# A change to a kernel

A Trainium2 kernel in Tile for eight cores. Each change is traced through the code before it is run; then its result is given, and at the end why.

## The inputs

From the reference program:

~~~python
kernel_name = 'mk_recurrent_d2_jaxref_r8_aeaab0'
~~~

The reference program's inputs, by name, type and shape, before any split over the cores:

~~~text
L0_attn_hidden_states: bfloat16 [2, 512, 256]
L0_attn_Wq: bfloat16 [256, 256]
L0_attn_Wk: bfloat16 [256, 64]
L0_attn_Wv: bfloat16 [256, 64]
L0_attn_Wo: bfloat16 [256, 256]
L0_ffn_w_gate_up: bfloat16 [2048, 256]
L0_ffn_w_down: bfloat16 [256, 1024]
L1_attn_W_in: bfloat16 [768, 256]
L1_attn_b_in: bfloat16 [768]
L1_attn_W_out: bfloat16 [256, 256]
L1_attn_b_out: bfloat16 [256]
L1_ffn_router_w: bfloat16 [256, 8]
L1_ffn_gate_w: bfloat16 [8, 256, 512]
L1_ffn_up_w: bfloat16 [8, 256, 512]
L1_ffn_down_w: bfloat16 [8, 512, 256]
~~~

## The kernel

This version passes the check below. Lines that stand in the diff are not repeated here, as marked.

~~~python
import numpy as np
import ml_dtypes
from concourse import mybir
import concourse.bass as bass
BF = mybir.dt.bfloat16
F32 = mybir.dt.float32
F16 = mybir.dt.float16
U32 = mybir.dt.uint32
# ... lines 9 to 14 stand in the diff
def _tables():
    f0 = 1.0 / THETA ** (np.arange(0, 8, 2, dtype=np.float32) / 8.0)
# ... lines 17 to 23 stand in the diff
    own = np.zeros((8, 128, 4 * 128 + 8), np.float32)
    for r in range(8):
        t = slice((r % 4) * 128, (r % 4) * 128 + 128)
        own[r, :, 0:128] = c1[t].T
        own[r, :, 128:256] = s1[t].T
        own[r, :, 256:384] = c1[t]
        own[r, :, 384:512] = s1[t]
        own[r, :, 512 + (r // 4) * 4: 516 + (r // 4) * 4] = 1.0
    cst = np.zeros((128, 128 + 8), np.float32)
    cst[:, 0:128] = np.eye(128)
    cst[:, 128:136] = np.arange(8)[None, :]
    bf = ml_dtypes.bfloat16
    return cs0, own.reshape(8 * 128, 520).astype(bf), cst.astype(bf)
def kernel(tc, ins, outs):
    nc = tc.nc
    V, A, G, T, S = nc.vector, nc.scalar, nc.gpsimd, nc.tensor, nc.sync
    cs0_np, own_np, cst_np = _tables()
    cs0_d = nc.inline_tensor(cs0_np, name="cs0_tab")
    own_d = nc.inline_tensor(own_np, name="own_tab")
    cst_d = nc.inline_tensor(cst_np, name="cst_tab")
# ... lines 44 to 75 stand in the diff
        for c in range(2):
            for g in (0, 1024):
# ... lines 78 to 95 stand in the diff
        for e in range(8):
# ... lines 97 to 351 stand in the diff
        qr = cp.tile([128, 2, 128], BF, name="qr")
# ... lines 353 to 399 stand in the diff
        V.tensor_tensor(out=fin[:], in0=yp[:], in1=g1[:], op=ALU.mult)
        res = cp.tile([128, 256], BF, name="res")
        V.tensor_tensor(out=res[:], in0=fin[:], in1=x1[:], op=ALU.add)
        every = cp.tile([128, 8, 256], BF, name="every")
        with tc.collective(replica_groups=[list(range(8))], shared_outs=[every[:]], sems=1) as cc:
            (recv,) = cc.sems
            inc = cc.remote_dma_broadcast_einops(every[:], res[:], remote_sem=recv, repeat="R p f -> S p R f")
            cc.wait_inc(recv, inc, acquire=[every[:]])
        S.dma_start(out=out.rearrange("b s d -> (b s) d").rearrange("(r p) f -> p r f", p=128), in_=every[:])
~~~

## The check

Each version is built for the chip and then run in the instruction-level simulator with its race detector on. The run must end, and the outputs must be finite and agree with the reference within bounds. A version can fail by a data race, a semaphore race, a deadlock, NaN or inf, wrong values, a read of memory that it has not written, or a refusal by the build. The simulator fills memory that was never written with NaN and refuses most reads of bytes that still belong to an earlier tile. Tile gives a tile its slot at its first write; tiles of one tag take their slots in the order in which the code first writes them, while other ready work may be reordered; a deadlock over slots is found when the kernel is built. The race detector takes semaphore waits and drains, with what follows from them, as order. Queue order serves between TensorE's matmuls and transposes, except in the row-tile case below; on another engine it does not order a compute instruction's write after an earlier compute instruction's read, whatever the distance. It also counts as data races, when nothing orders them, two engines on one PSUM bank and 32-partition quadrant, reads included; two matmuls from different row tiles of one tiling mode into one bank and quadrant; and two Pool instructions in which different Q7 cores both read or both write the same 16 partitions, the cores being counted from each operand's start partition. A wait on an engine's compute instruction covers its earlier compute instructions. Most reads of SBUF or PSUM bytes last written under another tensor's name are refused, padding included.

## Change 1, to the kernel above

~~~diff
--- before.py
+++ after.py
@@ -9,6 +9,7 @@
 ALU = mybir.AluOpType
 AX = mybir.AxisListType
 ACTF = mybir.ActivationFunctionType
+ENG = mybir.EngineType
 THETA = 10000.0
 def input_shard_spec():
     return {"L0_attn_hidden_states": ("core_a", None, None)}
@@ -17,7 +18,7 @@
     pos = np.arange(512, dtype=np.float32)
     ang = pos[:, None] * np.repeat(f0, 2)[None, :]
     sg8 = np.where(np.arange(8) % 2 == 0, -1.0, 1.0)[None, :]
-    cs0 = np.concatenate([np.cos(ang), np.sin(ang) * sg8], axis=1).astype(np.float32)
+    cs0 = np.concatenate([np.cos(ang), np.ones((512, 8)), np.sin(ang) * sg8], axis=1).astype(np.float32)
     f1 = 1.0 / THETA ** (np.arange(0, 128, 2, dtype=np.float32) / 128.0)
     a1 = pos[:, None] * np.repeat(f1, 2)[None, :]
     c1, s1 = np.cos(a1), np.sin(a1) * np.where(np.arange(128) % 2 == 0, -1.0, 1.0)[None, :]
@@ -44,32 +45,22 @@
     x = ins["L0_attn_hidden_states"][:, :, :].rearrange("b s d -> (b s) d")
     out = outs[0]
     with tc.sbuf_pool(name="c", bufs=1) as cp, tc.sbuf_pool(name="w", bufs=2) as wp, \
-            tc.psum_pool(name="ps", bufs=1) as pp:
-        def psS(shape, dt=F32, name="S"):
-            return pp.tile(shape, dt, name=name, tag="S", bufs=3)
-        def psT(shape, dt=F32, name="T"):
-            return pp.tile(shape, dt, name=name, tag="T", bufs=2)
-        def psM(shape, dt=F32, name="M"):
-            return pp.tile(shape, dt, name=name, tag="M", bufs=3)
-        pid = A.partition_id()
+            tc.psum_pool(name="ps", bufs=1) as pp, \
+            tc.manual_schedule(engines={ENG.PE, ENG.Activation, ENG.DVE, ENG.Pool, ENG.SP}):
+        bank = {"S": 3, "T": 2, "mp": 1, "gu": 1, "ops": 1}
+        def ps(tag, shape, dt=F32):
+            return pp.tile(shape, dt, name=tag, tag=tag, bufs=bank[tag])
         xb = cp.tile([128, 4, 256], BF, name="xb")
-        S.dma_start(out=xb[:], in_=x.rearrange("(a p) d -> p a d", p=128))
-        xo = cp.tile([128, 256], BF, name="xo")
-        A.dma_start(out=xo[:], in_=x[bass.ds((pid % 4) * 128, 128), :])
-        rpq = cp.tile([128, 16], F32, name="rpq")
-        A.dma_start(out=rpq[:], in_=cs0_d[bass.ds((pid % 4) * 128, 128), :])
-        own = cp.tile([128, 520], BF, name="own")
-        A.dma_start(out=own[:], in_=own_d[bass.ds(pid * 128, 128), :])
+        A.dma_start(out=xb[:], in_=x.rearrange("(a p) d -> p a d", p=128))
         xT = cp.tile([128, 2, 512], BF, name="xT")
         S.dma_start_transpose(out=xT[:], in_=x)
+        wx = cp.tile([128, 2, 544], BF, name="wx")
+        A.dma_start(out=wx[:, :, 0:64], in_=ins["L0_attn_Wk"].rearrange("(k p) c -> p k c", p=128))
+        A.dma_start(out=wx[:, :, 64:128], in_=ins["L0_attn_Wv"].rearrange("(k p) c -> p k c", p=128))
+        A.dma_start(out=wx[:, :, 160:416], in_=ins["L0_attn_Wq"].rearrange("(k p) c -> p k c", p=128))
         cst = cp.tile([128, 136], BF, name="cst")
         S.dma_start(out=cst[:], in_=cst_d[:, :])
-        wkv = cp.tile([128, 2, 128], BF, name="wkv")
-        S.dma_start(out=wkv[:, :, 0:64], in_=ins["L0_attn_Wk"].rearrange("(k p) c -> p k c", p=128))
-        S.dma_start(out=wkv[:, :, 64:128], in_=ins["L0_attn_Wv"].rearrange("(k p) c -> p k c", p=128))
-        wq = cp.tile([128, 2, 256], BF, name="wq")
-        S.dma_start(out=wq[:], in_=ins["L0_attn_Wq"].rearrange("(k p) c -> p k c", p=128))
-        rpk = cp.tile([128, 4, 16], F32, name="rpk")
+        rpk = cp.tile([128, 4, 24], F32, name="rpk")
         S.dma_start(out=rpk[:], in_=cs0_d[:, :].rearrange("(a p) c -> p a c", p=128))
         wguT = cp.tile([128, 2, 2048], BF, name="wguT")
         wgu = ins["L0_ffn_w_gate_up"]
@@ -78,18 +69,20 @@
                 S.dma_start_transpose(out=wguT[:, :, g + c * 512:g + c * 512 + 512], in_=wgu[g + c * 512:g + c * 512 + 512, :])
         wdT = cp.tile([128, 8, 256], BF, name="wdT")
         S.dma_start_transpose(out=wdT[:], in_=ins["L0_ffn_w_down"][:, :])
-        wo = cp.tile([128, 2, 256], BF, name="wo")
-        S.dma_start(out=wo[:], in_=ins["L0_attn_Wo"].rearrange("(k p) c -> p k c", p=128))
         winT = cp.tile([128, 2, 768], BF, name="winT")
         S.dma_start_transpose(out=winT[:], in_=ins["L1_attn_W_in"][:, :])
         woT = cp.tile([128, 2, 256], BF, name="woT")
         S.dma_start_transpose(out=woT[:], in_=ins["L1_attn_W_out"][:, :])
-        bpad = cp.tile([128, 1024 + 128], BF, name="bpad")
-        G.memset(bpad[:], 0.0)
+        wo = cp.tile([128, 2, 256], BF, name="wo")
+        S.dma_start(out=wo[:], in_=ins["L0_attn_Wo"].rearrange("(k p) c -> p k c", p=128))
+        bpad = cp.tile([1, 1024 + 128], BF, name="bpad")
         S.dma_start(out=bpad[0:1, 0:768], in_=ins["L1_attn_b_in"].rearrange("(o n) -> o n", o=1))
         S.dma_start(out=bpad[0:1, 768:1024], in_=ins["L1_attn_b_out"].rearrange("(o n) -> o n", o=1))
         rw = cp.tile([128, 2, 8], BF, name="rw")
         S.dma_start(out=rw[:], in_=ins["L1_ffn_router_w"].rearrange("(k p) e -> p k e", p=128))
+        pids = S.partition_id()
+        own = cp.tile([128, 520], BF, name="own")
+        S.dma_start(out=own[:], in_=own_d[bass.ds(pids * 128, 128), :])
         gw = [cp.tile([128, 2, 512], BF, name=f"gw{e}") for e in range(8)]
         uw = [cp.tile([128, 2, 512], BF, name=f"uw{e}") for e in range(8)]
         dw = [cp.tile([128, 4, 256], BF, name=f"dw{e}") for e in range(8)]
@@ -97,255 +90,372 @@
             S.dma_start(out=gw[e][:], in_=ins["L1_ffn_gate_w"][e].rearrange("(k p) i -> p k i", p=128))
             S.dma_start(out=uw[e][:], in_=ins["L1_ffn_up_w"][e].rearrange("(k p) i -> p k i", p=128))
             S.dma_start(out=dw[e][:], in_=ins["L1_ffn_down_w"][e].rearrange("(k p) i -> p k i", p=128))
+        pidp = T.partition_id()
+        pidv = V.partition_id()
         idb = cst[:, 0:128]
-        mhalf = cp.tile([128, 8], F32, name="mhalf")
-        G.memset(mhalf[:], -0.5)
-        onesb = cp.tile([128, 128], BF, name="onesb")
-        G.memset(onesb[:], 1.0)
-        kx = cp.tile([128, 4, 4, 64], BF, name="kx")
-        G.memset(kx[:], 0.0)
-        G.memset(kx[:, :, :, 48:49], 1.0)
+        meanw = cp.tile([128, 128], BF, name="meanw")
+        V.memset(meanw[:], 1.0 / 256)
+        onesb = cp.tile([1, 128], BF, name="onesb")
+        V.memset(onesb[:], 1.0)
+        mhalf = cp.tile([128, 4], F32, name="mhalf")
+        V.memset(mhalf[:], -0.5)
+        kx = cp.tile([128, 16, 64], BF, name="kx")
+        V.memset(kx[:], 0.0)
+        V.memset(kx[:, :, 48:49], 1.0)
         qx = cp.tile([128, 2, 4, 2, 64], BF, name="qx")
-        G.memset(qx[:], 0.0)
+        V.memset(qx[:], 0.0)
         negm = cp.tile([128, 8, 128], BF, name="negm")
-        G.memset(negm[:], 0.0)
+        V.memset(negm[:], 0.0)
         ve = cp.tile([128, 4, 4, 33], BF, name="ve")
-        G.memset(ve[:], 1.0)
-        def ln_stats(xt, n, name):
-            mv = wp.tile([128, n, 2], F32, name=name + "mv")
-            for i in range(n):
-                st = wp.tile([128, 6], F32, name=name + "st")
-                V.bn_stats(out=st[:], in_=xt(i))
-                V.bn_aggr(out=mv[:, i, :], in_=st[:])
-            rs = wp.tile([128, n], F32, name=name + "rs")
-            G.tensor_scalar(out=rs[:], in0=mv[:, :, 1], scalar1=1e-5, scalar2=None, op0=ALU.add)
-            G.tensor_tensor(out=rs[:], in0=rs[:], in1=mhalf[:, 0:n], op=ALU.pow)
-            return mv, rs
-        mvb, rsb = ln_stats(lambda i: xb[:, i, :], 4, "b")
-        mvo, rso = ln_stats(lambda i: xo[:], 1, "o")
-        nmr = cp.tile([128, 5], F32, name="nmr")
-        V.scalar_tensor_tensor(out=nmr[:, 0:4], in0=mvb[:, :, 0], scalar=-1.0, in1=rsb[:], op0=ALU.mult, op1=ALU.mult)
-        rsq = cp.tile([128, 1], F32, name="rsq")
-        V.tensor_scalar(out=rsq[:], in0=rso[:], scalar1=0.25, scalar2=None, op0=ALU.mult)
-        V.scalar_tensor_tensor(out=nmr[:, 4:5], in0=mvo[:, :, 0], scalar=-1.0, in1=rsq[:], op0=ALU.mult, op1=ALU.mult)
-        csp = psT([128, 384])
-        for k in range(2):
-            T.matmul(csp[:, 0:128], lhsT=onesb[:], rhs=wkv[:, k, :], start=k == 0, stop=k == 1)
-        for k in range(2):
-            T.matmul(csp[:, 128:384], lhsT=onesb[:], rhs=wq[:, k, :], start=k == 0, stop=k == 1)
-        tk = cp.tile([128, 4, 128], F32, name="tk")
+        V.memset(ve[:], 1.0)
+        dum = cp.tile([128, 8], F32, name="dum")
+        V.memset(dum[:], 0.0)
+        A.activation(dum[:, 0:4], dum[:, 4:8], ACTF.Exp)
+        for lo, n, b in ((128, 4, 0), (416, 16, 160)):
+            src = wx[:, :, b:b + n * 16].rearrange("p k (h d) -> p k h d", d=16)
+            dst = wx[:, :, lo:lo + n * 8].rearrange("p k (h d) -> p k h d", d=8)
+            for o in range(2):
+                for k in range(2):
+                    G.tensor_copy(dst[:, k, :, o:8:2], src[:, k, :, 1 - o:8:2])
+        ssq = cp.tile([128, 4], F32, name="ssq")
         for i in range(4):
-            A.activation(tk[:, i, :], csp[:, 0:128], ACTF.Copy, scale=nmr[:, i:i + 1])
-        tq = cp.tile([128, 256], F32, name="tq")
-        A.activation(tq[:], csp[:, 128:384], ACTF.Copy, scale=nmr[:, 4:5])
-        xop = psM([128, 2, 128], BF)
-        for k in range(2):
-            T.transpose(xop[:, k, :], xo[:, k * 128:(k + 1) * 128], idb)
-        xoT = cp.tile([128, 2, 128], BF, name="xoT")
-        A.copy(xoT[:], xop[:])
-        kvp = psS([128, 4, 128])
+            sqd = wp.tile([128, 256], BF, name="sqd")
+            A.activation(sqd[:], xb[:, i, :], ACTF.Square, scale=1.0 / 16, accum_out=ssq[:, i:i + 1])
+        mps = ps("gu", [128, 4])
         for i in range(4):
             for k in range(2):
-                T.matmul(kvp[:, i, :], lhsT=xT[:, k, i * 128:(i + 1) * 128], rhs=wkv[:, k, :], start=k == 0, stop=k == 1)
-        kvn = cp.tile([128, 4, 128], F32, name="kvn")
+                T.matmul(mps[:, i:i + 1], lhsT=xT[:, k, i * 128:(i + 1) * 128], rhs=meanw[:, 0:1], start=k == 0, stop=k == 1)
+        csk = ps("S", [128, 160])
+        csq = ps("S", [128, 384])
+        for k in range(2):
+            T.matmul(csk[:], lhsT=meanw[:], rhs=wx[:, k, 0:160], start=k == 0, stop=k == 1)
+        kvp = [ps("T", [128, 2, 160]) for _ in range(2)]
         for i in range(4):
-            V.scalar_tensor_tensor(out=kvn[:, i, :], in0=kvp[:, i, :], scalar=rsb[:, i:i + 1], in1=tk[:, i, :], op0=ALU.mult, op1=ALU.add)
-        qps = psS([128, 256])
-        for k in range(2):
-            T.matmul(qps[:], lhsT=xoT[:, k, :], rhs=wq[:, k, :], start=k == 0, stop=k == 1)
+            for k in range(2):
+                T.matmul(kvp[i // 2][:, i % 2, :], lhsT=xT[:, k, i * 128:(i + 1) * 128], rhs=wx[:, k, 0:160], start=k == 0, stop=k == 1)
+        for k in range(2):
+            T.matmul(csq[:], lhsT=meanw[:], rhs=wx[:, k, 160:544], start=k == 0, stop=k == 1)
+        qps = ps("S", [128, 384])
+        for k in range(2):
+            T.matmul(qps[:], lhsT=xT[:, k, bass.ds((pidp % 4) * 128, 128)], rhs=wx[:, k, 160:544], start=k == 0, stop=k == 1)
+        cs = cp.tile([128, 544], F32, name="cs")
+        A.activation(cs[:, 0:160], csk[:], ACTF.Copy, scale=256.0)
+        A.activation(cs[:, 160:544], csq[:], ACTF.Copy, scale=256.0)
+        sc = cp.tile([128, 4, 2], F32, name="sc")
+        V.tensor_scalar(out=sc[:, :, 1], in0=mps[:], scalar1=-1.0, scalar2=None, op0=ALU.mult)
+        m2 = cp.tile([128, 4], F32, name="m2")
+        V.scalar_tensor_tensor(out=m2[:], in0=sc[:, :, 1], scalar=-1.0, in1=sc[:, :, 1], op0=ALU.mult, op1=ALU.mult)
+        var = cp.tile([128, 4], F32, name="var")
+        V.scalar_tensor_tensor(out=var[:], in0=ssq[:], scalar=1e-5, in1=m2[:], op0=ALU.add, op1=ALU.add)
+        G.tensor_tensor(out=sc[:, :, 0], in0=var[:], in1=mhalf[:], op=ALU.pow)
+        kvu = cp.tile([128, 4, 160], F32, name="kvu")
+        for i in range(4):
+            V.scalar_tensor_tensor(out=kvu[:, i, :], in0=cs[:, 0:160], scalar=sc[:, i, 1:2], in1=kvp[i // 2][:, i % 2, :], op0=ALU.mult, op1=ALU.add)
+        so = cp.tile([128, 2], F32, name="so")
+        own_v = pidv % 4
+        V.tensor_copy(so[:].unsqueeze(1), sc[:, bass.ds(own_v, 1), :])
+        qu = cp.tile([128, 384], F32, name="qu")
+        V.scalar_tensor_tensor(out=qu[:], in0=cs[:, 160:544], scalar=so[:, 1:2], in1=qps[:], op0=ALU.mult, op1=ALU.add)
+        rk = cp.tile([128, 4, 24], F32, name="rk")
+        V.tensor_tensor(out=rk[:], in0=rpk[:], in1=sc[:, :, 0:1].broadcast_to([128, 4, 24]), op=ALU.mult)
+        rq = cp.tile([128, 24], F32, name="rq")
+        V.tensor_scalar(out=rq[:].unsqueeze(1), in0=rk[:, bass.ds(own_v, 1), :], scalar1=0.25, scalar2=None, op0=ALU.mult)
+        kn = cp.tile([128, 4, 4, 16], F32, name="kn")
+        ks = cp.tile([128, 4, 4, 8], F32, name="ks")
+        V.tensor_tensor(out=kn[:], in0=kvu[:, :, 0:64].rearrange("p t (v d) -> p t v d", d=16), in1=rk[:, :, 0:16].unsqueeze(2).broadcast_to([128, 4, 4, 16]), op=ALU.mult)
+        V.tensor_tensor(out=ks[:], in0=kvu[:, :, 128:160].rearrange("p t (v d) -> p t v d", d=8), in1=rk[:, :, 16:24].unsqueeze(2).broadcast_to([128, 4, 4, 8]), op=ALU.mult)
+        V.tensor_tensor(out=kn[:, :, :, 0:8], in0=kn[:, :, :, 0:8], in1=ks[:], op=ALU.add)
+        knf = kn[:].rearrange("p t v d -> p (t v) d")
+        A.copy(kx[:, :, 0:32].rearrange("p a (r d) -> p a r d", r=2), knf.unsqueeze(2).broadcast_to([128, 16, 2, 16]))
         qn = cp.tile([128, 16, 16], F32, name="qn")
-        V.scalar_tensor_tensor(out=qn[:].rearrange("p h d -> p (h d)"), in0=qps[:], scalar=rsq[:], in1=tq[:], op0=ALU.mult, op1=ALU.add)
-        kr = cp.tile([128, 4, 4, 8], F32, name="kr")
-        kr2 = cp.tile([128, 4, 4, 8], F32, name="kr2")
-        kv4 = kvn[:, :, 0:64].rearrange("p t (v d) -> p t v d", v=4)
-        for t in range(4):
-            rb = lambda a: a.unsqueeze(1).broadcast_to([128, 4, a.shape[-1]])
-            V.tensor_tensor(out=kr[:, t], in0=kv4[:, t, :, 0:8], in1=rb(rpk[:, t, 0:8]), op=ALU.mult)
-            G.tensor_tensor(out=kr2[:, t, :, 0:8:2], in0=kv4[:, t, :, 1:8:2], in1=rb(rpk[:, t, 8:16:2]), op=ALU.mult)
-            G.tensor_tensor(out=kr2[:, t, :, 1:8:2], in0=kv4[:, t, :, 0:8:2], in1=rb(rpk[:, t, 9:16:2]), op=ALU.mult)
-            V.tensor_tensor(out=kv4[:, t, :, 0:8], in0=kr[:, t], in1=kr2[:, t], op=ALU.add)
-        qr0 = cp.tile([128, 16, 8], F32, name="qr0")
-        qr2 = cp.tile([128, 16, 8], F32, name="qr2")
-        rq = lambda a: a.unsqueeze(1).broadcast_to([128, 16, a.shape[-1]])
-        V.tensor_tensor(out=qr0[:], in0=qn[:, :, 0:8], in1=rq(rpq[:, 0:8]), op=ALU.mult)
-        G.tensor_tensor(out=qr2[:, :, 0:8:2], in0=qn[:, :, 1:8:2], in1=rq(rpq[:, 8:16:2]), op=ALU.mult)
-        G.tensor_tensor(out=qr2[:, :, 1:8:2], in0=qn[:, :, 0:8:2], in1=rq(rpq[:, 9:16:2]), op=ALU.mult)
-        V.tensor_tensor(out=qn[:, :, 0:8], in0=qr0[:], in1=qr2[:], op=ALU.add)
-        A.copy(kx[:, :, :, 0:16], kv4)
-        G.tensor_copy(kx[:, :, :, 16:32], kx[:, :, :, 0:16])
-        V.tensor_tensor(out=kx[:, :, :, 32:48], in0=kv4, in1=kx[:, :, :, 0:16], op=ALU.subtract)
+        qs = cp.tile([128, 16, 8], F32, name="qs")
+        V.tensor_tensor(out=qn[:], in0=qu[:, 0:256].rearrange("p (h d) -> p h d", d=16), in1=rq[:, 0:16].unsqueeze(1).broadcast_to([128, 16, 16]), op=ALU.mult)
+        V.tensor_tensor(out=qs[:], in0=qu[:, 256:384].rearrange("p (h d) -> p h d", d=8), in1=rq[:, 16:24].unsqueeze(1).broadcast_to([128, 16, 8]), op=ALU.mult)
+        V.tensor_tensor(out=qn[:, :, 0:8], in0=qn[:, :, 0:8], in1=qs[:], op=ALU.add)
+        qxf = qx[:].rearrange("p a j u c -> p (a j) (u c)")
+        qv = [qn[:, vp * 8:vp * 8 + 8, :].rearrange("p (u j) d -> p j u d", u=2) for vp in range(2)]
         for vp in range(2):
-            qv = qn[:, vp * 8:vp * 8 + 8, :].rearrange("p (u j) d -> p j u d", u=2)
-            A.copy(qx[:, vp, :, :, 0:16], qv)
-            G.tensor_copy(qx[:, vp, :, :, 32:48], qx[:, vp, :, :, 0:16])
-            V.tensor_tensor(out=qx[:, vp, :, :, 16:32], in0=qv, in1=qx[:, vp, :, :, 0:16], op=ALU.subtract)
-        vv = kvn[:, :, 64:128].rearrange("p t (v d) -> p t v d", v=4)
-        A.copy(ve[:, :, :, 0:16], vv)
+            A.copy(qx[:, vp, :, :, 0:16], qv[vp])
+            A.copy(qx[:, vp, :, :, 32:48], qv[vp])
+        V.tensor_tensor(out=kx[:, :, 32:48], in0=knf, in1=kx[:, :, 0:16], op=ALU.subtract)
+        for vp in range(2):
+            V.tensor_tensor(out=qx[:, vp, :, :, 16:32], in0=qv[vp], in1=qx[:, vp, :, :, 0:16], op=ALU.subtract)
+        xo = cp.tile([128, 256], BF, name="xo")
+        V.tensor_copy(xo[:].unsqueeze(1), xb[:, bass.ds(own_v, 1), :])
+        xn = cp.tile([128, 256], F32, name="xn")
+        xh = cp.tile([128, 2, 256], BF, name="xh")
+        V.tensor_scalar(out=xn[:], in0=xo[:], scalar1=so[:, 1:2], scalar2=so[:, 0:1], op0=ALU.add, op1=ALU.mult)
+        G.tensor_copy(xh[:, 0, :], xn[:])
+        G.tensor_tensor(out=xh[:, 1, :], in0=xn[:], in1=xh[:, 0, :], op=ALU.subtract)
+        vn = cp.tile([128, 4, 64], F32, name="vn")
+        G.tensor_tensor(out=vn[:], in0=kvu[:, :, 64:128], in1=sc[:, :, 0:1].broadcast_to([128, 4, 64]), op=ALU.mult)
+        vv = vn[:].rearrange("p t (v d) -> p t v d", v=4)
+        G.tensor_copy(ve[:, :, :, 0:16], vv)
         G.tensor_tensor(out=ve[:, :, :, 16:32], in0=vv, in1=ve[:, :, :, 0:16], op=ALU.subtract)
         kT = cp.tile([128, 2, 512], BF, name="kT")
-        kxf = kx[:].rearrange("p t v c -> p t (v c)")
-        qxf = qx[:].rearrange("p a j u c -> p (a j) (u c)")
+        kxf = kx[:].rearrange("p (t v) c -> p t (v c)", v=4)
         qT = cp.tile([128, 8, 128], BF, name="qT")
         for vp in range(2):
-            ktp = psT([128, 512], BF)
+            ktp = ps("T", [128, 512], BF)
             for t in range(4):
                 T.transpose(ktp[:, t * 128:(t + 1) * 128], kxf[:, t, vp * 128:(vp + 1) * 128], idb)
             A.copy(kT[:, vp, :], ktp[:])
-            qtp = psS([128, 4, 128], BF)
+            qtp = ps("mp" if vp else "gu", [128, 4, 128], BF)
             for j in range(4):
                 T.transpose(qtp[:, j, :], qxf[:, vp * 4 + j, :], idb)
-            V.tensor_copy(qT[:, vp * 4:vp * 4 + 4, :], qtp[:])
-        xn = cp.tile([128, 256], F32, name="xn")
-        V.tensor_scalar(out=xn[:], in0=xo[:], scalar1=mvo[:, 0, 0:1], scalar2=rso[:, 0:1], op0=ALU.subtract, op1=ALU.mult)
-        xh = cp.tile([128, 2, 256], BF, name="xh")
-        G.tensor_copy(xh[:, 0, :], xn[:])
-        G.tensor_tensor(out=xh[:, 1, :], in0=xn[:], in1=xh[:, 0, :], op=ALU.subtract)
-        xhp = psM([128, 4, 128], BF)
+            (V.tensor_copy if vp == 0 else A.copy)(qT[:, vp * 4:vp * 4 + 4, :], qtp[:])
+        xhp = ps("ops", [128, 4, 128], BF)
         for u in range(2):
             for k in range(2):
                 T.transpose(xhp[:, u * 2 + k, :], xh[:, u, k * 128:(k + 1) * 128], idb)
         xhT = cp.tile([128, 4, 128], BF, name="xhT")
         A.copy(xhT[:], xhp[:])
-        h0 = cp.tile([128, 2, 8, 128], BF, name="h0")
-        hf = cp.tile([128, 8, 128], F32, name="hf")
-        for c in range(2):
-            gp = psM([128, 4, 128])
-            up = psM([128, 4, 128])
-            for p, base in ((gp, 0), (up, 1024)):
-                for b in range(4):
-                    o = base + (c * 4 + b) * 128
-                    for u in range(4):
-                        T.matmul(p[:, b, :], lhsT=wguT[:, u % 2, o:o + 128], rhs=xhT[:, u, :], start=u == 0, stop=u == 3)
-            sg = wp.tile([128, 4, 128], F32, name="sg")
-            A.activation(sg[:], gp[:], ACTF.Silu)
-            cc = slice(c * 4, c * 4 + 4)
-            V.tensor_tensor(out=hf[:, cc, :], in0=up[:], in1=sg[:], op=ALU.mult)
-            G.tensor_copy(h0[:, 0, cc, :], hf[:, cc, :])
-            G.tensor_tensor(out=h0[:, 1, cc, :], in0=hf[:, cc, :], in1=h0[:, 0, cc, :], op=ALU.subtract)
         q2 = cp.tile([128, 8, 128], BF, name="q2")
-        pT = [cp.tile([128, 4, 128], F16, name=f"pT{h}") for h in range(16)]
         atT = cp.tile([128, 2, 2, 128], BF, name="atT")
         rc = cp.tile([128, 16], F32, name="rc")
         af = cp.tile([128, 16, 16], F32, name="af")
         ah = cp.tile([128, 2, 2, 128], BF, name="ah")
-        for vp in range(2):
-            ops = psM([128, 8, 33])
-            for jj in range(2):
-                for j in (jj * 2, jj * 2 + 1):
-                    for u in range(2):
-                        sl = slice(64 * u, 64 * u + 64)
-                        sp = psS([128, 512])
-                        T.matmul(sp[:], lhsT=qT[sl, vp * 4 + j, :], rhs=kT[sl, vp, :], start=True, stop=True, tile_position=(64 * u, 0))
-                        V.tensor_reduce(out=negm[:, vp * 4 + j, 64 * u + 48:64 * u + 49], in_=sp[:], axis=AX.X, op=ALU.max, negate=True)
-                w0 = vp * 4 + jj * 2
-                mp = psT([128, 2, 128])
-                for i in range(2):
-                    T.matmul(mp[:, i, :], lhsT=idb, rhs=qT[:, w0 + i, :], start=True, stop=False)
-                    T.matmul(mp[:, i, :], lhsT=negm[:, w0 + i, :], rhs=idb, start=False, stop=True)
-                A.copy(q2[:, w0:w0 + 2, :], mp[:])
-                for j in (jj * 2, jj * 2 + 1):
-                    for u in range(2):
-                        sl = slice(64 * u, 64 * u + 64)
-                        h = u * 4 + j
-                        st = psT([128, 4, 128])
-                        for t in range(4):
-                            T.matmul(st[:, t, :], lhsT=kT[sl, vp, t * 128:(t + 1) * 128], rhs=q2[sl, vp * 4 + j, :], start=True, stop=True, tile_position=(64 * u, 0))
-                        A.activation(pT[vp * 8 + h][:], st[:], ACTF.Exp)
-                for j in (jj * 2, jj * 2 + 1):
-                    for u in range(2):
-                        h = u * 4 + j
-                        for t in range(4):
-                            T.matmul(ops[:, h, :], lhsT=pT[vp * 8 + h][:, t, :], rhs=ve[:, t, vp * 2 + u, :], start=t == 0, stop=t == 3)
+        h0 = cp.tile([128, 2, 8, 128], BF, name="h0")
+        sS, opsT, pT = {}, {}, {}
+        def strip(u):
+            return slice(64 * u, 64 * u + 64)
+        def Smm(w, u):
+            if w > 7:
+                return
+            sS[w, u] = ps("S", [128, 512])
+            T.matmul(sS[w, u][:], lhsT=qT[strip(u), w, :], rhs=kT[strip(u), w // 4, :], start=True, stop=True, tile_position=(64 * u, 0))
+        def mx(w, u):
+            if w > 7:
+                return
+            V.tensor_reduce(out=negm[:, w, 64 * u + 48:64 * u + 49], in_=sS[w, u][:], axis=AX.X, op=ALU.max, negate=True)
+        def aug(w):
+            if w > 7:
+                return
+            mp = ps("mp", [128, 128])
+            T.matmul(mp[:], lhsT=idb, rhs=qT[:, w, :], start=True, stop=False)
+            T.matmul(mp[:], lhsT=negm[:, w, :], rhs=idb, start=False, stop=True)
+            A.copy(q2[:, w, :], mp[:])
+        def st(w, u):
+            sp = ps("T", [128, 4, 128])
+            for t in range(4):
+                T.matmul(sp[:, t, :], lhsT=kT[strip(u), w // 4, t * 128:(t + 1) * 128], rhs=q2[strip(u), w, :], start=True, stop=True, tile_position=(64 * u, 0))
+            pT[w, u] = wp.tile([128, 4, 128], F16, name="pT", tag="pT", bufs=5)
+            A.activation(pT[w, u][:], sp[:], ACTF.Exp)
+        def pv(w, u):
+            if w < 0:
+                return
+            vp, j = w // 4, w % 4
+            if j == 0 and u == 0:
+                opsT[vp] = ps("ops", [128, 8, 33])
+            for t in range(4):
+                T.matmul(opsT[vp][:, u * 4 + j, :], lhsT=pT[w, u][:, t, :], rhs=ve[:, t, vp * 2 + u, :], start=t == 0, stop=t == 3)
+        def norm(vp):
+            o = opsT[vp]
             hs = slice(vp * 8, vp * 8 + 8)
-            V.reciprocal(rc[:, hs], ops[:, :, 32])
-            V.tensor_reduce(out=af[:, hs, :], in_=ops[:, :, 0:32].rearrange("p h (s d) -> p h d s", s=2), axis=AX.X, op=ALU.add)
+            V.reciprocal(rc[:, hs], o[:, :, 32])
+            V.tensor_reduce(out=af[:, hs, :], in_=o[:, :, 0:32].rearrange("p h (s d) -> p h d s", s=2), axis=AX.X, op=ALU.add)
             V.tensor_tensor(out=af[:, hs, :], in0=af[:, hs, :], in1=rc[:, hs].unsqueeze(2).broadcast_to([128, 8, 16]), op=ALU.mult)
             avf = af[:, hs, :].rearrange("p h d -> p (h d)")
-            V.tensor_copy(ah[:, vp, 0, :], avf)
-            V.tensor_tensor(out=ah[:, vp, 1, :], in0=avf, in1=ah[:, vp, 0, :], op=ALU.subtract)
-            tp = psT([128, 2, 128], BF)
+            E = V if vp else G
+            E.tensor_copy(ah[:, vp, 0, :], avf)
+            E.tensor_tensor(out=ah[:, vp, 1, :], in0=avf, in1=ah[:, vp, 0, :], op=ALU.subtract)
+        def normT(vp):
+            tp = ps("mp", [128, 2, 128], BF)
             for u in range(2):
                 T.transpose(tp[:, u, :], ah[:, vp, u, :], idb)
-            V.tensor_copy(atT[:, vp], tp[:])
-        s0 = psS([128, 256])
-        for vp in range(2):
-            for u in range(2):
-                T.matmul(s0[:], lhsT=atT[:, vp, u, :], rhs=wo[:, vp, :], start=vp + u == 0, stop=vp + u == 2)
-        f0 = psM([128, 256])
+            (V.tensor_copy if vp else A.copy)(atT[:, vp], tp[:])
+        gu = {}
+        def ffn_mm(n):
+            c, m = divmod(n, 16)
+            if m == 0:
+                gu[c] = ps("gu", [128, 4, 128])
+            s, u = divmod(m, 4)
+            o = (s // 2) * 1024 + (c * 2 + s % 2) * 128
+            T.matmul(gu[c][:, s, :], lhsT=wguT[:, u % 2, o:o + 128], rhs=xhT[:, u, :], start=u == 0, stop=u == 3)
+        def ffn_act(c):
+            th = wp.tile([128, 2, 128], F32, name="th")
+            A.activation(th[:], gu[c][:, 0:2, :], ACTF.Tanh, scale=0.5)
+            gs = wp.tile([128, 2, 128], F32, name="gs")
+            A.copy(gs[:], gu[c][:, 0:2, :])
+            V.scalar_tensor_tensor(out=th[:], in0=th[:], scalar=1.0, in1=gu[c][:, 2:4, :], op0=ALU.add, op1=ALU.mult)
+            hf = wp.tile([128, 2, 128], F32, name="hf")
+            G.tensor_tensor(out=hf[:], in0=th[:], in1=gs[:], op=ALU.mult)
+            cc = slice(c * 2, c * 2 + 2)
+            G.tensor_copy(h0[:, 0, cc, :], hf[:])
+            G.tensor_tensor(out=h0[:, 1, cc, :], in0=hf[:], in1=h0[:, 0, cc, :], op=ALU.subtract)
+        f0 = [None]
+        def down(c):
+            if c == 0:
+                f0[0] = ps("gu", [128, 256])
+            for b in (c * 2, c * 2 + 1):
+                for u in range(2):
+                    T.matmul(f0[0][:], lhsT=h0[:, u, b, :], rhs=wdT[:, b, :], start=u + b == 0, stop=u == 1 and b == 7)
+        Smm(0, 0)
+        Smm(0, 1)
+        Smm(1, 0)
+        mx(0, 0)
+        Smm(1, 1)
+        mx(0, 1)
+        aug(0)
+        Smm(2, 0)
+        nf, fill = 0, (4, 12, 8, 8, 8, 8, 16, 0)
+        for w in range(8):
+            mx(w + 1, 0)
+            st(w, 0)
+            Smm(w + 2, 1)
+            pv(w - 1, 0)
+            pv(w - 1, 1)
+            done = []
+            for _ in range(fill[w]):
+                ffn_mm(nf)
+                nf += 1
+                if nf % 16 == 0:
+                    done.append(nf // 16 - 1)
+            if w == 4:
+                norm(0)
+            if w == 6:
+                normT(0)
+                s0 = None
+            mx(w + 1, 1)
+            aug(w + 1)
+            Smm(w + 3, 0)
+            st(w, 1)
+            for c in done:
+                ffn_act(c)
+            if w == 7:
+                for c in range(3):
+                    down(c)
+        A.activation(dum[:, 0:4], dum[:, 4:8], ACTF.Silu)
+        pv(7, 0)
+        pv(7, 1)
+        norm(1)
+        down(3)
+        s0 = ps("S", [128, 256])
         for u in range(2):
-            for b in range(8):
-                T.matmul(f0[:], lhsT=h0[:, u, b, :], rhs=wdT[:, b, :], start=u + b == 0, stop=u * b == 7)
+            T.matmul(s0[:], lhsT=atT[:, 0, u, :], rhs=wo[:, 0, :], start=u == 0, stop=False)
         g0 = cp.tile([128, 256], F32, name="g0")
-        A.activation(g0[:], f0[:], ACTF.Silu)
+        A.activation(g0[:], f0[0][:], ACTF.Silu, scale=0.5)
+        normT(1)
+        for u in range(2):
+            T.matmul(s0[:], lhsT=atT[:, 1, u, :], rhs=wo[:, 1, :], start=False, stop=u == 1)
         x1 = cp.tile([128, 256], F32, name="x1")
         V.tensor_tensor(out=x1[:], in0=s0[:], in1=g0[:], op=ALU.mult)
         V.tensor_tensor(out=x1[:], in0=x1[:], in1=xo[:], op=ALU.add)
-        mv1, rs1 = ln_stats(lambda i: x1[:], 1, "l")
+        st1 = cp.tile([128, 6], F32, name="st1")
+        mv1 = cp.tile([128, 2], F32, name="mv1")
+        rs1 = cp.tile([128, 1], F32, name="rs1")
+        V.bn_stats(out=st1[:], in_=x1[:])
+        V.bn_aggr(out=mv1[:], in_=st1[:])
+        V.tensor_scalar(out=rs1[:], in0=mv1[:, 1:2], scalar1=1e-5, scalar2=None, op0=ALU.add)
+        G.tensor_tensor(out=rs1[:], in0=rs1[:], in1=mhalf[:, 0:1], op=ALU.pow)
+        xn1 = cp.tile([128, 256], BF, name="xn1")
+        V.tensor_scalar(out=xn1[:], in0=x1[:], scalar1=mv1[:, 0:1], scalar2=rs1[:], op0=ALU.subtract, op1=ALU.mult)
+        t1 = ps("mp", [128, 2, 128], BF)
+        for k in range(2):
+            T.transpose(t1[:, k, :], xn1[:, k * 128:(k + 1) * 128], idb)
+        x1T = cp.tile([128, 2, 128], BF, name="x1T")
+        A.copy(x1T[:], t1[:])
         xnf = cp.tile([128, 256], F32, name="xnf")
-        V.tensor_scalar(out=xnf[:], in0=x1[:], scalar1=mv1[:, 0, 0:1], scalar2=rs1[:, 0:1], op0=ALU.subtract, op1=ALU.mult)
-        xn1 = cp.tile([128, 256], BF, name="xn1")
-        A.activation(xn1[:], xnf[:], ACTF.Copy)
+        V.tensor_scalar(out=xnf[:], in0=x1[:], scalar1=mv1[:, 0:1], scalar2=rs1[:], op0=ALU.subtract, op1=ALU.mult)
         xl1 = cp.tile([128, 256], BF, name="xl1")
         V.tensor_tensor(out=xl1[:], in0=xnf[:], in1=xn1[:], op=ALU.subtract)
-        t1 = psT([128, 4, 128], BF)
-        for k in range(2):
-            T.transpose(t1[:, k, :], xn1[:, k * 128:(k + 1) * 128], idb)
-        x1T = cp.tile([128, 2, 128], BF, name="x1T")
-        V.tensor_copy(x1T[:], t1[:, 0:2])
-        t2 = psT([128, 2, 128], BF)
+        l1T = cp.tile([128, 2, 128], BF, name="l1T")
+        acc = cp.tile([128, 256], F32, name="acc")
+        mk = cp.tile([128, 8], F32, name="mk")
+        gps, ups, hhs = {}, {}, {}
+        def GU(e):
+            gps[e], ups[e] = ps("S", [128, 4, 128]), ps("T", [128, 4, 128])
+            for p, w in ((gps[e], gw[e]), (ups[e], uw[e])):
+                for b in range(4):
+                    for k in range(2):
+                        T.matmul(p[:, b, :], lhsT=w[:, k, b * 128:(b + 1) * 128], rhs=x1T[:, k, :], start=k == 0, stop=k == 1)
+            sg = wp.tile([128, 4, 128], BF, name="sg1")
+            A.activation(sg[:], gps[e][:], ACTF.Silu)
+            hhs[e] = wp.tile([128, 4, 128], BF, name="hh")
+            V.tensor_tensor(out=hhs[e][:], in0=ups[e][:], in1=sg[:], op=ALU.mult)
+        dop = {}
+        def D(e):
+            dop[e] = ps("gu" if e % 2 else "mp", [128, 256])
+            for b in range(4):
+                T.matmul(dop[e][:], lhsT=hhs[e][:, b, :], rhs=dw[e][:, b, :], start=b == 0, stop=b == 3)
+        def ACC(e):
+            if e == 0:
+                V.tensor_scalar(out=acc[:], in0=dop[e][:], scalar1=mk[:, 0:1], scalar2=None, op0=ALU.mult)
+            else:
+                V.scalar_tensor_tensor(out=acc[:], in0=dop[e][:], scalar=mk[:, e:e + 1], in1=acc[:], op0=ALU.mult, op1=ALU.add)
+        GU(0)
+        t2 = ps("mp", [128, 2, 128], BF)
         for k in range(2):
             T.transpose(t2[:, k, :], xl1[:, k * 128:(k + 1) * 128], idb)
-        l1T = cp.tile([128, 2, 128], BF, name="l1T")
         V.tensor_copy(l1T[:], t2[:])
-        kv = psS([128, 512])
+        kv = ps("ops", [128, 512])
         for k in range(2):
             T.matmul(kv[:], lhsT=x1T[:, k, :], rhs=winT[:, k, 256:768], start=k == 0, stop=False)
-        T.matmul(kv[:], lhsT=onesb[:], rhs=bpad[:, 256:768], start=False, stop=True)
-        lg = psM([128, 8])
+        T.matmul(kv[:], lhsT=onesb[:], rhs=bpad[0:1, 256:768], start=False, stop=True)
+        lg = ps("gu", [128, 8])
         for u, z in enumerate((x1T, l1T)):
             for k in range(2):
                 T.matmul(lg[:], lhsT=z[:, k, :], rhs=rw[:, k, :], start=u + k == 0, stop=u + k == 2)
+        lgs = cp.tile([128, 8], F32, name="lgs")
+        V.tensor_copy(lgs[:], lg[:])
+        mxv = cp.tile([128, 8], F32, name="mxv")
+        V.max(out=mxv[:], in_=lgs[:])
+        mi = cp.tile([128, 8], U32, name="mi")
+        V.max_index(out=mi[:], in_max=mxv[:], in_values=lgs[:])
+        mif = cp.tile([128, 1], F32, name="mif")
+        V.tensor_copy(mif[:], mi[:, 0:1])
+        pr = cp.tile([128, 1], F32, name="pr")
+        A.activation(pr[:], mxv[:, 0:1], ACTF.Tanh, scale=0.5)
         ksq = cp.tile([128, 256], BF, name="ksq")
         ss = cp.tile([128, 1], F32, name="ss")
         A.activation(ksq[:], kv[:, 0:256], ACTF.Square, accum_out=ss[:])
         vt = cp.tile([128, 256], BF, name="vt")
         A.copy(vt[:], kv[:, 256:512])
+        wb = cp.tile([128, 1], BF, name="wb")
         G.tensor_scalar(out=ss[:], in0=ss[:], scalar1=1e-24, scalar2=None, op0=ALU.max)
-        G.tensor_tensor(out=ss[:], in0=ss[:], in1=mhalf[:, 0:1], op=ALU.pow)
-        wb = cp.tile([128, 1], BF, name="wb")
-        G.tensor_copy(wb[:], ss[:])
+        G.tensor_tensor(out=wb[:], in0=ss[:], in1=mhalf[:, 0:1], op=ALU.pow)
+        GU(1)
+        V.tensor_scalar(out=pr[:], in0=pr[:], scalar1=0.5, scalar2=0.5, op0=ALU.mult, op1=ALU.add)
+        V.tensor_scalar(out=mk[:], in0=cst[:, 128:136], scalar1=mif[:], scalar2=pr[:], op0=ALU.is_equal, op1=ALU.mult)
+        D(0)
         vs = cp.tile([128, 128], BF, name="vs")
         vc = cp.tile([128, 128], BF, name="vc")
-        V.tensor_tensor(out=vs[:], in0=vt[:, 0:128], in1=own[:, 384:512], op=ALU.mult)
-        V.tensor_tensor(out=vc[:], in0=vt[:, 0:128], in1=own[:, 256:384], op=ALU.mult)
+        G.tensor_tensor(out=vs[:], in0=vt[:, 0:128], in1=own[:, 384:512], op=ALU.mult)
+        G.tensor_tensor(out=vc[:], in0=vt[:, 0:128], in1=own[:, 256:384], op=ALU.mult)
         p1 = cp.tile([128, 256], BF, name="p1")
         p2 = cp.tile([128, 128], BF, name="p2")
-        V.tensor_tensor(out=p1[:, 0:128], in0=kv[:, 0:128], in1=vc[:], op=ALU.mult)
+        ACC(0)
         V.tensor_tensor(out=p1[:, 128:256], in0=kv[:, 128:256], in1=vt[:, 128:256], op=ALU.mult)
         V.tensor_tensor(out=p2[:, 0:128:2], in0=kv[:, 1:128:2], in1=vs[:, 0:128:2], op=ALU.mult)
         V.tensor_tensor(out=p2[:, 1:128:2], in0=kv[:, 0:128:2], in1=vs[:, 1:128:2], op=ALU.mult)
-        aps = psM([128, 2])
+        V.tensor_tensor(out=p1[:, 0:128], in0=kv[:, 0:128], in1=vc[:], op=ALU.mult)
+        GU(2)
+        aps = ps("ops", [128, 2])
         T.matmul(aps[:, 0:1], lhsT=p1[:, 0:128], rhs=wb[:], start=True, stop=False)
         T.matmul(aps[:, 0:1], lhsT=p2[:], rhs=wb[:], start=False, stop=True)
         T.matmul(aps[:, 1:2], lhsT=p1[:, 128:256], rhs=wb[:], start=True, stop=True)
+        D(1)
         am = cp.tile([128, 2], F32, name="am")
         V.tensor_copy(am[:], aps[:])
+        ACC(1)
         aall = cp.tile([128, 8, 2], F32, name="aall")
         with tc.collective(replica_groups=[list(range(8))], shared_outs=[aall[:]], sems=1) as cc:
             (recv,) = cc.sems
             inc = cc.remote_dma_broadcast_einops(aall[:], am[:], remote_sem=recv, repeat="R p f -> S p R f")
             cc.wait_inc(recv, inc, acquire=[aall[:]])
-        asum = cp.tile([128, 2], F32, name="asum")
-        atmp = cp.tile([128, 8, 2], F32, name="atmp")
-        V.tensor_tensor(out=atmp[:], in0=aall[:], in1=own[:, 512:520].unsqueeze(2).broadcast_to([128, 8, 2]), op=ALU.mult)
-        V.tensor_reduce(out=asum[:], in_=atmp[:].rearrange("p r f -> p f r"), axis=AX.X, op=ALU.add)
         wqs = cp.tile([128, 2, 128], BF, name="wqs")
         G.tensor_copy(wqs[:, :, 0:128:2], winT[:, :, 1:128:2])
         G.tensor_copy(wqs[:, :, 1:128:2], winT[:, :, 0:128:2])
-        G.tensor_copy(bpad[:, 1024:1152:2], bpad[:, 1:128:2])
-        G.tensor_copy(bpad[:, 1025:1152:2], bpad[:, 0:128:2])
-        qq = psM([128, 3, 128])
-        for i, (w, b) in enumerate(((lambda k: winT[:, k, 0:128], bpad[:, 0:128]), (lambda k: winT[:, k, 128:256], bpad[:, 128:256]), (lambda k: wqs[:, k, :], bpad[:, 1024:1152]))):
+        G.tensor_copy(bpad[0:1, 1024:1152:2], bpad[0:1, 1:128:2])
+        G.tensor_copy(bpad[0:1, 1025:1152:2], bpad[0:1, 0:128:2])
+        GU(3)
+        D(2)
+        ACC(2)
+        GU(4)
+        D(3)
+        ACC(3)
+        qq = ps("S", [128, 3, 128])
+        for i, (w, b) in enumerate(((lambda k: winT[:, k, 0:128], bpad[0:1, 0:128]), (lambda k: winT[:, k, 128:256], bpad[0:1, 128:256]), (lambda k: wqs[:, k, :], bpad[0:1, 1024:1152]))):
             for k in range(2):
                 T.matmul(qq[:, i, :], lhsT=w(k), rhs=x1T[:, k, :], start=k == 0, stop=False)
             T.matmul(qq[:, i, :], lhsT=b, rhs=onesb[:], start=False, stop=True)
@@ -353,47 +463,31 @@
         qt = cp.tile([128, 2, 128], BF, name="qt")
         V.tensor_tensor(out=qt[:, 0, :], in0=qq[:, 0, :], in1=own[:, 0:128], op=ALU.mult)
         V.tensor_tensor(out=qt[:, 1, :], in0=qq[:, 2, :], in1=own[:, 128:256], op=ALU.mult)
-        V.tensor_copy(qr[:, 1, :], qq[:, 1, :])
+        A.copy(qr[:, 1, :], qq[:, 1, :])
         V.tensor_tensor(out=qr[:, 0, :], in0=qt[:, 0, :], in1=qt[:, 1, :], op=ALU.add)
-        lgs = cp.tile([128, 8], F32, name="lgs")
-        V.tensor_copy(lgs[:], lg[:])
-        mx = cp.tile([128, 8], F32, name="mx")
-        V.max(out=mx[:], in_=lgs[:])
-        mi = cp.tile([128, 8], U32, name="mi")
-        V.max_index(out=mi[:], in_max=mx[:], in_values=lgs[:])
-        mif = cp.tile([128, 1], F32, name="mif")
-        V.tensor_copy(mif[:], mi[:, 0:1])
-        pr = cp.tile([128, 1], F32, name="pr")
-        A.activation(pr[:], mx[:, 0:1], ACTF.Tanh, scale=0.5)
-        V.tensor_scalar(out=pr[:], in0=pr[:], scalar1=0.5, scalar2=0.5, op0=ALU.mult, op1=ALU.add)
-        mk = cp.tile([128, 8], F32, name="mk")
-        V.tensor_scalar(out=mk[:], in0=cst[:, 128:136], scalar1=mif[:], scalar2=pr[:], op0=ALU.is_equal, op1=ALU.mult)
-        acc = cp.tile([128, 256], F32, name="acc")
-        for e in range(8):
-            gp, up = psS([128, 4, 128]), psT([128, 4, 128])
-            for p, w in ((gp, gw[e]), (up, uw[e])):
-                for b in range(4):
-                    for k in range(2):
-                        T.matmul(p[:, b, :], lhsT=w[:, k, b * 128:(b + 1) * 128], rhs=x1T[:, k, :], start=k == 0, stop=k == 1)
-            sg = wp.tile([128, 4, 128], BF, name="sg1")
-            A.activation(sg[:], gp[:], ACTF.Silu)
-            hh = wp.tile([128, 4, 128], BF, name="hh")
-            V.tensor_tensor(out=hh[:], in0=up[:], in1=sg[:], op=ALU.mult)
-            op_ = psM([128, 256])
-            for b in range(4):
-                T.matmul(op_[:], lhsT=hh[:, b, :], rhs=dw[e][:, b, :], start=b == 0, stop=b == 3)
-            if e == 0:
-                V.tensor_scalar(out=acc[:], in0=op_[:], scalar1=mk[:, 0:1], scalar2=None, op0=ALU.mult)
-            else:
-                V.scalar_tensor_tensor(out=acc[:], in0=op_[:], scalar=mk[:, e:e + 1], in1=acc[:], op0=ALU.mult, op1=ALU.add)
+        GU(5)
+        D(4)
+        ACC(4)
+        GU(6)
+        D(5)
+        ACC(5)
+        asum = cp.tile([128, 2], F32, name="asum")
+        atmp = cp.tile([128, 8, 2], F32, name="atmp")
+        V.tensor_tensor(out=atmp[:], in0=aall[:], in1=own[:, 512:520].unsqueeze(2).broadcast_to([128, 8, 2]), op=ALU.mult)
+        V.tensor_reduce(out=asum[:], in_=atmp[:].rearrange("p r f -> p f r"), axis=AX.X, op=ALU.add)
         qa = cp.tile([128, 2, 128], BF, name="qa")
         for k in range(2):
             V.tensor_scalar(out=qa[:, k, :], in0=qr[:, k, :], scalar1=asum[:, k:k + 1], scalar2=None, op0=ALU.mult)
-        yp = psS([128, 256])
+        GU(7)
+        D(6)
+        ACC(6)
+        yp = ps("ops", [128, 256])
         T.matmul(yp[:], lhsT=idb, rhs=xn1[:], start=True, stop=False)
-        T.matmul(yp[:], lhsT=onesb[:], rhs=bpad[:, 768:1024], start=False, stop=False)
+        T.matmul(yp[:], lhsT=onesb[:], rhs=bpad[0:1, 768:1024], start=False, stop=False)
         for k in range(2):
             T.matmul(yp[:], lhsT=qa[:, k, :], rhs=woT[:, k, :], start=False, stop=k == 1)
+        D(7)
+        ACC(7)
         g1 = cp.tile([128, 256], F32, name="g1")
         A.activation(g1[:], acc[:], ACTF.Silu)
         fin = cp.tile([128, 256], F32, name="fin")
~~~

### Trace

1. Hunks in diff order.
- Imports and tables: `ENG`; `cs0` goes from 16 to 24 columns (cos, ones, sin).
- Setup: `manual_schedule` over five engines; PSUM tags S 3, T 2, mp 1, gu 1, ops 1; `wx` [128,2,544] replaces `wkv` and `wq`; `xo`, `rpq` and their loads go; `rpk` widens; `bpad` becomes one row without memset; `own` is loaded through `pids`.
- Layer 0: memsets move to V; statistics come from ACT squares and a PE mean; swapped weight columns give RoPE; own rows are chosen by `pidp`/`pidv`.
- Attention and FFN become one hand-ordered loop, with Tanh for Silu.
- Layer 1: experts `GU`/`D`/`ACC` are spread between the retention steps; biases use K=1 matmuls.

2. Banks. 3+2+1+1+1 = 8, the whole of PSUM. Largest tiles are [128,512] or [128,4,128] fp32, 2048 bytes; `kvp` is 2·160·4 = 1280 and `csq` 1536. Each fits one bank. The SBUF growth is small and the expert weights (48 KiB) are unchanged, so no sum is needed.

3. Table arithmetic. `rk[:, :, 0:16]` is rstd times (cos, 1), and `rk[:, :, 16:24]` is rstd times signed sin. The G copies write `dst[:, k, :, o:8:2]` from `src[:, k, :, 1 - o:8:2]`, four elements per head on each side, covering 128:160 and 416:544. With DMAs on 0:64, 64:128 and 160:416, all 544 columns have a writer before `csk` reads 0:160 and `csq` reads 160:544. `kn[:, :, :, 0:8]` plus `ks` is the old rotated pair.

4. Statistics. `Square` with scale 1/16 accumulates x²/256 into fp32 `ssq`. `meanw` is 1/256, exact in bf16, so `mps` is the mean; `sc[:, :, 1]` is −mean; `m2 = (−mean·−1)·(−mean) = −mean²`; `var = ssq + 1e-5 + m2`. `cs` is mean·256, the column sum, so `kvu = cs·(−mean) + kvp` is centred x times W. V later takes rstd in `vn`, K in `rk`, Q in `rq` with 0.25. The scaling is complete.

5. Dynamic reads. `xT[:, k, bass.ds((pidp % 4) * 128, 128)]` covers offsets 0, 128, 256, 384, all inside 512. `bass.ds(own_v, 1)` on `sc`, `rk` and `xb` takes rows 0 to 3 of four. Each engine uses its own id value. `xb` block a holds tokens a·128+p, the same rows the old `xo` load fetched.

6. Slots at the front, since every engine now runs in code order. Could a tile wait on a reader coded later? S: `csk`, `csq`, `qps` are read by A, A and V before `Smm(0, 0)`. T: both `kvp` are read by `kvu` before the two `ktp`. gu: `mps` is read into `sc` before `qtp`. mp takes the second `qtp`, ops takes `xhp`; all are evacuated before the loop. No cycle.

7. S in the loop. Order is (0,0),(0,1),(1,0), then `mx(0, 0)` before (1,1), and `mx(0, 1)` before (2,0). At w=0 `mx(1, 0)` precedes `Smm(2, 1)`, and `mx(1, 1)` precedes `Smm(3, 0)`. At w=4, (6,1) follows `mx(5, 0)` and (7,0) follows `mx(5, 1)`. At w=5 (7,1) follows `mx(6, 0)`; w=6 reduces both halves of 7; w=7 adds none. Three slots suffice.

8. T and pT. `st(w, 0)` and `st(w, 1)` each end in an Exp that empties the bank. Row tiles 0 and 64 go to separate tiles, and an Exp or a max stands between reuses of a bank. `pT` has at most three live: `[w-1,0]`, `[w-1,1]`, `[w,0]`; after `pv(w - 1, …)` fewer, against five slots.

9. ops and mp. `opsT[0]` receives j=3 at w=4 and `norm(0)` follows that same trip; `opsT[1]` is first written at w=5 by `pv(4, 0)`. `normT(0)` at w=6 takes mp after `aug(6)` was copied and is itself copied before `aug(7)`. `negm[:, w, :]` has both `mx` writes coded before `aug(w)`.

10. gu. Running totals of `fill` are 4, 16, 24, 32, 40, 48, 64, 64. Chunk 0 ends at w=1 with `ffn_act(0)` in that trip; chunk 1 starts at w=2 and ends at w=3; chunk 2 covers w=4,5; chunk 3 covers w=6 and is read there. `f0` starts at w=7. Block index: s=0,1 give gate blocks c·2+s, s=2,3 the matching up blocks. Each 4-matmul group closes before the next `start` in its bank, so clearing the bank's bits, as the Trainium skill's PSUM page describes, loses nothing. The `f0` and `s0` groups stay open only while other banks are written.

11. Tanh form. `(tanh(g/2)+1)·up·g` is twice silu(g)·up. `down` therefore doubles `f0`, and `A.activation(g0[:], f0[0][:], ACTF.Silu, scale=0.5)` halves it. Values match.

12. Bank sharing across engines. In `ffn_act`, A reads gate columns and V reads up columns of one bank. V's input `th` comes from the Tanh, but `A.copy(gs…)` comes after the Tanh; could it meet V's read? Tile orders two engines on one bank of one tensor by code order, so V follows the copy. The same holds for `qq` (V, A, V) and `kv` (A, then V). `manual_schedule` fixes order; that its waits are still generated rests on the builder, and the printed lines give no hand-made semaphores that would suggest otherwise.

13. Legality. G touches `wx`, `var`, `xh`, `kvu`, `vt`, `th`, `gs`, `af`: all SBUF. Each V instruction has at most one PSUM input, for example `kvu` (`cs` SBUF, `kvp` PSUM). All V and A writes to SBUF start at partition 0.

14. The one-row `bpad`. Is anything unwritten read? Columns 0:768 and 768:1024 come by DMA, 1024:1152 from G before `qq`. `onesb` is [1,128], so each bias matmul contracts one row, which adds the bias once as the zero-padded rows did. K=1 starts at row 0, so no second row tile at another position enters the bank.

15. Layer 1 slots. gu: `lg` is read by `lgs` before `D(1)`; `D(3)` follows `ACC(1)`. mp: `t1`, `t2`, then `D(0)`, whose `ACC(0)` precedes `D(2)`. ops: `kv` has its last read in `p1[:, 0:128]`, then `aps`, `am`, then `yp`. hh: two slots, `GU(2)` after `D(0)`, `GU(3)` after `D(1)`, `GU(7)` after `D(5)`. `qq` holds one S slot and `GU(5)` can use others. `mk` is written before `ACC(0)`.

16. Collective. Each core sends `am` before it waits, and `aall` has its own one-buffer space, so the earlier position creates no cross-core cycle. The weight transposes come earlier in code; Tile keeps transposes apart from remote sends.

17. Weighing. Slots, groups, writers and formulas all close. The riskiest new access is the single-bank gu tag passing from FFN chunks to `f0`, closed by `ffn_act(c)` standing in the trip that finishes each chunk. The remaining doubt is the builder's treatment of `manual_schedule` and of the dynamic matmul operand. The forecast is a pass.

Verdict before the run: it passes the check (chance of passing: 80 in 100).

### Result

The version passed the check.

## Why change 1 passed

A near version deadlocked:

~~~text
concourse.bass_interp.DeadlockException: Deadlock detected!
Tile gu_453 (needed by I-454, InstMatmult from kernel.py::274) is waiting for a slot of tag 'gu' (without tag= or offset=, a tile's tag is its name) of pool 'ps' (bufs=1); all of that tag's slots are held by gu_404.
If the tiles on a line above must be live at the same time, raise bufs= for their tag or give some of them another tag.
Core 0, ins I-455, InstMatmult from kernel.py::274 deadlocked waiting for instruction I-454, InstMatmult from kernel.py::274 to start in instruction I-455
[cut]
~~~

From that version to this one:

~~~diff
--- before.py
+++ after.py
@@ -299,5 +299,5 @@
         aug(0)
         Smm(2, 0)
-        nf = 0
+        nf, fill = 0, (4, 12, 8, 8, 8, 8, 16, 0)
         for w in range(8):
             mx(w + 1, 0)
@@ -307,11 +307,9 @@
             pv(w - 1, 1)
             done = []
-            if 1 <= w <= 5:
-                for _ in range(13):
-                    if nf < 64:
-                        ffn_mm(nf)
-                        nf += 1
-                        if nf % 16 == 0:
-                            done.append(nf // 16 - 1)
+            for _ in range(fill[w]):
+                ffn_mm(nf)
+                nf += 1
+                if nf % 16 == 0:
+                    done.append(nf // 16 - 1)
             if w == 4:
                 norm(0)
@@ -325,7 +323,7 @@
             for c in done:
                 ffn_act(c)
-            if w >= 6:
-                down((w - 6) * 2)
-                down((w - 6) * 2 + 1) if w == 6 else None
+            if w == 7:
+                for c in range(3):
+                    down(c)
         A.activation(dum[:, 0:4], dum[:, 4:8], ACTF.Silu)
         pv(7, 0)
~~~

The tightest place is the one-slot tag: `bank` gives `"gu": 1`, and `ffn_mm` takes a new tile with `gu[c] = ps("gu", [128, 4, 128])` whenever m is 0. That first write must wait until `ffn_act` has read the previous chunk. `ffn_act(c)` is coded after the trip's whole FFN loop, so no trip may finish one chunk and begin the next.

`fill` guarantees this. Its running totals are 4, 16, 24, 32, 40, 48, 64, 64; every chunk boundary (16, 32, 48, 64) falls at the end of a trip, with `ffn_act` following in that same trip.

The near version issued 13 per trip from w=1. At w=2 it coded matmuls 13 to 25, so `ffn_mm(16)` asked for the second tile before `ffn_act(0)` was coded. Under `manual_schedule` TensorE stops there. The ScalarE Tanh, the first of the three reads that would free the tile, stands behind `A.copy(q2[:, w, :], mp[:])` of `aug(3)`, whose matmuls stand behind the blocked one.

The message fits: `gu_453` waits while the one slot is held by `gu_404`, likely chunks 1 and 0. The rule, a slot taken at first write in code order, comes from the checker's description; the message shows the wait. The deadlock was found in the build, so nothing of it reached a chip.

The trace in hindsight. The forecast was right. Step 10 decided it: its totals put each chunk's end at a trip's end.

Step 17 names too little: `ffn_act(c)` "standing in the trip that finishes each chunk" was also true of the deadlocked version. What counts is that no new chunk starts earlier in that trip.

Step 1 is false in that `xo` goes: only its load does, and V now fills the tile from `xb`.

Step 2 is false in "The SBUF growth is small": the total falls, since sixteen `pT` tiles of 1 KiB per partition become five slots, which together with the dropped tiles outweighs the new tiles.

Step 12 is false in "`qq` (V, A, V)": the reads are V, V, A, and the last V add reads `qt`.

Step 16 is false in "the earlier position": the collective now stands later among the experts, after `GU(0)` to `GU(2)`, `D(0)` and `D(1)`.

The pass settles the doubt about `manual_schedule` and the dynamic matmul operand for the build and the simulator only. Step 12's waits rested on the builder.

To carry over. When work for a one-slot PSUM tag is spread over the trips of a hand-ordered loop, check from the running totals that no trip first writes the next tile before the code that reads out the last one.
